# A change to a kernel

A Trainium2 kernel in Tile. Each change is traced through the code before it is run; then its result is given, and at the end why.

## The inputs

The reference program's inputs, by name, type and shape:

~~~text
x: float32 [6250, 256]
src: int32 [100000]
dst: int32 [100000]
edge_weight: float32 [100000]
L0_mix_Wqkv: float32 [768, 256]
L0_mix_bqkv: float32 [768]
L0_mix_Wproj: float32 [256, 256]
L0_mix_bproj: float32 [256]
L0_mix_temperature: float32 [1, 8, 1, 1]
L0_ffn_gate_w: float32 [256, 16]
L0_ffn_gate_b: float32 [16]
L0_ffn_w1: float32 [16, 256, 512]
L0_ffn_b1: float32 [16, 512]
L0_ffn_w2: float32 [16, 512, 256]
L0_ffn_b2: float32 [16, 256]
L0_ffn_gamma: float32 [256]
L0_ffn_beta: float32 [256]
~~~

## The kernel

This version passes the check below. Parts that the changes do not touch are left out, as marked.

~~~python
from contextlib import ExitStack
import concourse.bass as bass
import concourse.tile as tile
from concourse import mybir
from concourse.bass import ds
from concourse.masks import make_identity
from concourse._compat import with_exitstack
F32 = mybir.dt.float32
BF16 = mybir.dt.bfloat16
I32 = mybir.dt.int32
U32 = mybir.dt.uint32
AF = mybir.ActivationFunctionType
ALU = mybir.AluOpType
AX = mybir.AxisListType
PSUM = bass.MemoryType.PSUM
DRAM = bass.MemoryType.DRAM
P = 128
LN_EPS = 1e-5
NORM_EPS = 1e-12
GRP = 4
COLS = 8
RUN = 32
SUB = 18
def n_chunks(items, bins):
    return (items + bins * (P - 1)) // P
@with_exitstack
def gps_kernel(ctx: ExitStack, tc: tile.TileContext, x, src, dst, ew, wqkvT, bqkv, wprojT, bproj,
               temp, gate_w, gate_b, wpack, b2, gamma, beta, out):
    nc = tc.nc
    N, C = x.shape
    H = temp.shape[1]
    D = C // H
    NE = gate_w.shape[1]
    ROW = wpack.shape[1]
    KC = C // P
    FF = next(f for f in range(P, 8192, P) if KC * f + (f // P) * C + f // P == ROW)
    NF = FF // P
    EP, EC = src.shape
    NT = (N + P - 1) // P
    CHM = n_chunks(2 * N, NE)
    SCALE = float(D) ** 0.25
    ND = D // 2 + 1
    NQ = ND * D
    FW = NQ + D + 1
    HH = P // D
    NF2 = H // HH
    FPC = P // D
    NJ = (ND - 1) // FPC
    MAIN = (ND - 1) * D
    TAIL = FW - MAIN
    KG0 = NF2 * TAIL
    KS0 = KG0 + NF2 * P
    HD = D // 2
    assert MAIN == 512 and NJ * FPC == ND - 1 and KS0 + NF2 <= 512
    NS = EC // COLS
    HC = COLS // 2
    LIST = SUB * P
    BROW = LIST + RUN
    NROW = 2 * NT * BROW + P * RUN
    assert EC == NS * COLS and NT <= 64 and EP < P and EP > 96 and N < 2 ** 13
    assert C == KC * P and HH * D == P and NF2 == KC and GRP * P == 512
    def rows_of(t):
        return min(P, N - t * P)
    groups = [list(range(g, min(g + GRP, NT))) for g in range(0, NT, GRP)]
    def rows_dma(eng, dram, sb, g, store):
        full = [t for t in g if rows_of(t) == P]
        if full:
            d = dram[full[0] * P:(full[-1] + 1) * P, :].rearrange("(t p) c -> p t c", p=P)
            s = sb[:, :len(full), :]
            eng.dma_start(d, s) if store else eng.dma_start(s, d)
        for t in g:
            r = rows_of(t)
            if r < P:
                d, s = dram[t * P:t * P + r, :], sb[:r, t - g[0], :]
                eng.dma_start(d, s) if store else eng.dma_start(s, d)
    const = ctx.enter_context(tc.tile_pool(name="const", bufs=1))
    dram = ctx.enter_context(tc.tile_pool(name="dram", bufs=1, space=DRAM))
    big = ctx.enter_context(tc.tile_pool(name="big", bufs=1))
    xn_d = dram.tile([N, C], F32, name="xn_d")
    xb_d = dram.tile([NT * P, C], F32, name="xb_d")
    es_d = [dram.tile([2 * NROW], F32, name=f"es{i}_d") for i in range(2)]
    ln_d = dram.tile([1 + NT * P, C], F32, name="ln_d")
    ys_d = dram.tile([1 + 2 * NT * P + P, C], F32, name="ys_d")
    WROW = ROW + C
    wp_d = dram.tile([NE * P, WROW], F32, name="wp_d")
    hold = big.tile([P, GRP * len(groups), C], F32, name="hold")
    acc = big.tile([P, NT, C], F32, name="acc")
    def early(o, dtype=F32):
        return acc.rearrange("p t c -> p (t c)")[:, o * EC:(o + 1) * EC].bitcast(dtype)
# ... lines 90 to 93 left out
    ident = const.tile([P, P], F32, name="ident")
    make_identity(nc, ident)
    ones = const.tile([P, P], F32, name="ones")
    nc.vector.memset(ones, 1.0)
    before = const.tile([P, P], F32, name="before")
    nc.gpsimd.affine_select(out=before, in_=ones, pattern=[[1, P]], base=0, channel_multiplier=-1,
                            compare_op=ALU.is_gt, fill=0.0)
    iota = const.tile([P, P], F32, name="iota")
    nc.gpsimd.iota(iota, pattern=[[1, P]], base=0, channel_multiplier=0,
                   allow_small_or_imprecise_dtypes=True)
    pidx = const.tile([P, 1], F32, name="pidx")
    nc.gpsimd.iota(pidx, pattern=[[0, 1]], base=0, channel_multiplier=1,
                   allow_small_or_imprecise_dtypes=True)
    zeros = const.tile([P, 512], F32, name="zeros")
# ... lines 108 to 111 left out
    wp = const.tile([P, KC, C], F32, name="wp")
    nc.sync.dma_start(wp, wprojT.rearrange("(k p) f -> p k f", p=P))
    gw = const.tile([P, KC, NE], F32, name="gw")
    nc.sync.dma_start(gw, gate_w.rearrange("(k p) f -> p k f", p=P))
    def row_bcast(v, n, name, t=None):
        if t is None:
            t = const.tile([P, n], F32, name=name)
        nc.sync.dma_start(t, bass.AP(tensor=v.tensor, offset=v.offset, ap=[[0, P], [1, n]]))
        return t
# ... lines 121 to 125 left out
    fac = const.tile([P, 2, H], F32, name="fac")
# ... lines 127 to 129 left out
    eps = const.tile([P, 2, H], F32, name="eps")
    nc.vector.memset(eps[:, 0], NORM_EPS / SCALE)
    nc.vector.memset(eps[:, 1], NORM_EPS)
    NTE = NT + (-NT) % GRP
    ohall = const.tile([P, NTE, 2, NE], BF16, name="ohall")
    nc.gpsimd.memset(ohall, 0.0)
    rankm = const.tile([P, NT, 2], F32, name="rankm")
    nc.vector.memset(rankm, 0.0)
    top = const.tile([P, NT, 2], F32, name="top")
    nc.vector.memset(top, 0.0)
    WBUF = 3
    assert WBUF < CHM <= 512
    widx = const.tile([P, CHM], I32, name="widx")
    gidx = const.tile([P, CHM], I32, name="gidx")
    sidx = const.tile([P, CHM], I32, name="sidx")
    jidx = const.tile([P, CHM], F32, name="jidx")
    nc.gpsimd.iota(jidx, pattern=[[1, CHM]], base=0, channel_multiplier=0,
                   allow_small_or_imprecise_dtypes=True)
    entry = const.tile([P, 2 * NT], F32, name="entry")
    nc.gpsimd.iota(entry, pattern=[[1, 2 * NT]], base=1, channel_multiplier=2 * NT,
                   allow_small_or_imprecise_dtypes=True)
    spill = const.tile([P, 1], F32, name="spill")
    nc.gpsimd.iota(spill, pattern=[[0, 1]], base=1 + 2 * NT * P, channel_multiplier=1,
                   allow_small_or_imprecise_dtypes=True)
    beforeb = const.tile([P, P], BF16, name="beforeb")
    nc.vector.tensor_copy(beforeb, before)
    onesb = const.tile([P, P], BF16, name="onesb")
    nc.vector.memset(onesb, 1.0)
    ctr = const.tile([P, D + D], F32, name="ctr")
# ... lines 159 to 162 left out
    pair = const.tile([P, ND - 1, D], F32, name="pair")
    c0 = ctr[:, :]
    nc.vector.tensor_tensor(
        pair, bass.AP(tensor=c0.tensor, offset=c0.offset, ap=[c0.ap[0], [0, ND - 1], [1, D]]),
        bass.AP(tensor=c0.tensor, offset=c0.offset, ap=[c0.ap[0], [1, ND - 1], [1, D]]), op=ALU.add)
# ... lines 168 to 170 left out
    half = const.tile([P, HH, HD], F32, name="half")
    nc.vector.tensor_add(half, idv[:, :, :HD], idv[:, :, HD:])
    headof = const.tile([P, HH], F32, name="headof")
    nc.vector.tensor_reduce(headof, idv, AX.X, ALU.add)
    headof2 = const.tile([P, HH], F32, name="headof2")
    nc.vector.tensor_reduce(headof2, ident.rearrange("p (a h c) -> p h a c", h=HH, c=HD), AX.XY, ALU.add)
    blk1 = const.tile([P, HH, D], F32, name="blk1")
    nc.vector.tensor_copy(blk1, headof[:, :, None].to_broadcast([P, HH, D]))
    s4 = const.tile([P, 1], F32, name="s4")
    nc.vector.memset(s4, SCALE ** 4)
    qT = [hold[:, GRP * g:GRP * (g + 1), :].rearrange("p t c -> p (t c)")
          .rearrange("p (k n) -> p k n", k=KC) for g in range(len(groups))]
    wsq = const.tile([P, NF2, NJ, P], F32, name="wsq")
    wtl = const.tile([NF2 * HH * HD, NF2, P], F32, name="wtl")
    wlin = const.tile([P, NF2, P], F32, name="wlin")
    wden = const.tile([P, NF2, P], F32, name="wden")
    wcol = const.tile([P, 2, NF2], F32, name="wcol")
    def inv_std(pool, var, w):
        s = pool.tile([P, GRP], F32, name="std", bufs=2)
        nc.vector.tensor_scalar(s[:, :w], var, LN_EPS, None, op0=ALU.add)
        nc.scalar.activation(s[:, :w], s[:, :w], AF.Sqrt)
        nc.vector.reciprocal(s[:, :w], s[:, :w])
        return s
    def stats(mv, i, src_ap, r, pool):
        st = pool.tile([P, 6], F32, name="bst", bufs=3)
        nc.vector.bn_stats(st[:r], src_ap)
        nc.vector.bn_aggr(mv[:r, i, :], st[:r])
    def transposed(pool, ps_pool, src_ap, r, name, ps_name):
        ps = ps_pool.tile([P, KC, P], F32, name=ps_name)
        for k in range(KC):
            nc.tensor.transpose(ps[:, k, :r], src_ap[:, k * P:(k + 1) * P], ident[:r, :r])
        t = pool.tile([P, KC, P], F32, name=name, bufs=2)
        nc.scalar.copy(t[:, :, :r], ps[:, :, :r])
        return t
    def features(pool, ext, h0, r):
        f = pool.tile([P, HH, FW], F32, name="feat", tag="feat", bufs=2)
# ... lines 207 to 219 left out
    edge = nodes.enter_context(tc.tile_pool(name="edge", bufs=1))
    pgn = nodes.enter_context(tc.tile_pool(name="pgnn", bufs=1, space=PSUM))
    dsti = edge.tile([P, NT, SUB], I32, name="dsti")
    lane = edge.tile([P, NT, SUB], F32, name="lane")
    wedge = edge.tile([P, NT, SUB], F32, name="wedge")
    okf = edge.tile([P, 1], F32, name="okf")
    flag = edge.tile([1, 1], I32, name="flag")
    per = 2 * NROW // P
    assert NROW * 2 == per * P
    for e in es_d:
        v = e.rearrange("(p n) -> p n", p=P)
        for o in range(0, per, 2048):
            n = min(2048, per - o)
            z = bass.AP(tensor=zeros.tensor, offset=zeros.offset,
                        ap=[zeros.ap[0], [0, n // 512], [1, 512]]) if n % 512 == 0 else None
            if z is not None:
                nc.scalar.dma_start(v[:, o:o + n].rearrange("p (a b) -> p a b", b=512), z)
            else:
                for q in range(o, o + n, 512):
                    m = min(512, o + n - q)
                    nc.scalar.dma_start(v[:, q:q + m], zeros[:, :m])
    srt = ExitStack()
    sp = srt.enter_context(tc.tile_pool(name="sort", bufs=1))
    spp = srt.enter_context(tc.tile_pool(name="sort_p", bufs=1, space=PSUM))
    if rows_of(NT - 1) < P:
        nc.sync.dma_start(xb_d[N:NT * P, :], zeros[:NT * P - N, :C])
    nc.sync.dma_start(ln_d[0:1, :], zeros[:1, :C])
    if rows_of(NT - 1) < P:
        r0 = rows_of(NT - 1)
        nc.sync.dma_start(ln_d[1:, :].rearrange("(p t) c -> p t c", t=NT)[r0:, NT - 1, :],
                          zeros[:P - r0, :C])
    binf = sp.tile([P, EC], F32, name="binf")
    rec = sp.tile([P, EC, 2], F32, name="rec")
# ... lines 253 to 260 left out
    rank = sp.tile([P, EC], F32, name="rank")
    pick = sp.tile([P, NS + 1], BF16, name="pick")
    isrow = sp.tile([P, 1], F32, name="isrow")
    nc.vector.tensor_scalar(isrow, pidx, float(EP), None, op0=ALU.is_equal)
    nc.vector.tensor_copy(pick, isrow.to_broadcast([P, NS + 1]))
    live = sp.tile([P, 1], F32, name="live")
    base = sp.tile([P, 1], F32, name="base")
    upper = sp.tile([P, 1], F32, name="upper")
    spare = sp.tile([P, 1], F32, name="spare")
    nc.vector.tensor_scalar(upper, pidx, 64.0, None, op0=ALU.is_ge)
    nc.vector.scalar_tensor_tensor(spare, upper, -64.0, pidx, op0=ALU.mult, op1=ALU.add)
    nc.vector.tensor_scalar(live, spare, float(NT), None, op0=ALU.is_lt)
    nc.vector.scalar_tensor_tensor(base, upper, float(NT), spare, op0=ALU.mult, op1=ALU.add)
    nc.vector.tensor_scalar(base, base, float(BROW), None, op0=ALU.mult)
# ... lines 275 to 281 left out
    room = sp.tile([P, 1], F32, name="room")
    nc.vector.memset(room, float(LIST))
    OHB = 5
    ohs, ohfs, crows = [], [], []
    for i in range(OHB):
        ohs.append(sp.tile([P, COLS * NT + 16], BF16, name=f"oh{i}"))
        ohfs.append(sp.tile([P, COLS * NT + 16], F32, name=f"ohf{i}"))
        crows.append(sp.tile([P, 2, 64], BF16, name=f"crow{i}"))
        nc.gpsimd.memset(ohfs[i], 0.0)
        nc.gpsimd.memset(crows[i], 0.0)
    cum = spp.tile([P, 512], F32, name="cum")
    nc.tensor.matmul(cum, ones, zeros, start=True, stop=False, skip_group_check=True)
    rks, crs, ros, runs, idxs = {}, {}, {}, {}, {}
    def hot(s):
        oh = ohs[s % OHB]
        nc.vector.tensor_tensor(
            oh[:EP, :COLS * NT].rearrange("p (c b) -> p c b", b=NT),
            iota[:EP, None, :NT].to_broadcast([EP, COLS, NT]),
            binf[:EP, s * COLS:(s + 1) * COLS, None].to_broadcast([EP, COLS, NT]), op=ALU.is_equal)
        nc.scalar.copy(ohfs[s % OHB][:EP, :COLS * NT], oh[:EP, :COLS * NT])
        rk = spp.tile([P, COLS, NT], F32, name="rk", bufs=2)
        ohc = oh[:EP, :COLS * NT].rearrange("p (c b) -> p c b", b=NT)
        nc.tensor.matmul(rk, beforeb[:EP, :], ohc, start=True, stop=False, skip_group_check=True)
        for h in range(2):
            c0 = h * HC
            for k in range(1, HC):
                nc.tensor.matmul(rk[:, c0 + k:c0 + HC, :], onesb[:EP, :], ohc[:, c0:c0 + HC - k, :],
                                 start=False, stop=k == HC - 1, skip_group_check=True)
        rks[s] = rk
    def counts(s):
        crow = crows[s % OHB]
        nc.scalar.copy(crow[96:, :, :NT],
                       rks[s][96:].rearrange("p (h c) b -> p h c b", h=2)[:, :, HC - 1, :])
        for lo, h, o in ((0, 0, 1), (0, 1, 1), (64, 0, 0), (64, 1, 1)):
            nc.tensor.matmul(cum[lo:lo + 64, s + o:NS + 1], crow[96:, h, :], pick[96:, s + o:], start=False,
                             stop=False, skip_group_check=True)
    def place(s):
        rk, oh = rks.pop(s), ohs[s % OHB]
        prod = sp.tile([P, COLS, NT], F32, name="prod", bufs=2)
        nc.vector.tensor_tensor(prod[:EP], rk[:EP],
                                oh[:EP, :COLS * NT].rearrange("p (c b) -> p c b", b=NT), op=ALU.mult)
        rs = rank[:EP, s * COLS:(s + 1) * COLS]
        nc.vector.tensor_reduce(rs, prod[:EP], AX.X, ALU.add)
        ohr = sp.tile([P, COLS, RUN], F32, name="ohr", bufs=2)
        nc.vector.tensor_tensor(ohr[:EP], iota[:EP, None, :RUN].to_broadcast([EP, COLS, RUN]),
                                rs[:, :, None].to_broadcast([EP, COLS, RUN]), op=ALU.is_equal)
        cr = sp.tile([P, COLS, RUN, 2], F32, name="cr", bufs=3)
        nc.gpsimd.tensor_tensor(cr[:EP], ohr[:EP, :, :, None].to_broadcast([EP, COLS, RUN, 2]),
                                rec[:EP, s * COLS:(s + 1) * COLS, None, :]
                                .to_broadcast([EP, COLS, RUN, 2]), op=ALU.mult)
        crs[s] = cr
    def collect(s):
        cr, ohf = crs.pop(s), ohfs[s % OHB]
        ro = spp.tile([P, 2 * RUN], F32, name="ro", bufs=2)
        for c in range(HC):
            for h in range(2):
                k = h * HC + c
                nc.tensor.matmul(ro[64 * h:64 * h + 64], ohf[:EP, k * NT:k * NT + 64],
                                 cr[:EP, k].rearrange("p r f -> p (r f)"), start=c == 0, stop=c == HC - 1,
                                 skip_group_check=True)
        ros[s] = ro
    def evict(s):
        run = sp.tile([P, 2 * RUN], F32, name="run", bufs=4)
        nc.scalar.copy(run, ros.pop(s))
        idx = sp.tile([P, 1], I32, name="idx", bufs=4)
        left = sp.tile([P, 1], F32, name="left", bufs=4)
        nc.scalar.activation(left, cum[:, s:s + 1], AF.Relu, scale=-1.0, bias=room)
        nc.scalar.activation(idx, left, AF.Identity, scale=live, bias=base)
        runs[s], idxs[s] = run, idx
    def scatter(s):
        e = es_d[s % 2]
        nc.gpsimd.indirect_dma_start(
            out=e.rearrange("(n k) -> n k", k=2 * RUN),
            out_offset=bass.IndirectOffsetOnAxis(ap=idxs.pop(s), axis=1), in_=runs.pop(s), in_offset=None)
    lns = {}
    def norm_load(g):
        xg = sp.tile([P, GRP, C], F32, name="xl", bufs=2)
        rows_dma(nc.sync, x, xg, g, False)
        mv = sp.tile([P, GRP, 2], F32, name="mvl", bufs=2)
        if rows_of(g[-1]) < P:
            nc.vector.memset(mv, 1.0)
        lns[g[0]] = xg, mv
    def norm_stats(t):
        xg, mv = lns[t - t % GRP]
        stats(mv, t % GRP, xg[:rows_of(t), t % GRP, :], rows_of(t), sp)
    def norm_out(g):
        xg, mv = lns.pop(g[0])
        rows_dma(nc.sync, xb_d, xg, g, True)
        rstd = inv_std(sp, mv[:, :len(g), 1], len(g))
        nb = sp.tile([P, GRP], F32, name="nb", bufs=2)
        nc.vector.scalar_tensor_tensor(nb[:, :len(g)], mv[:, :len(g), 0], -1.0, rstd[:, :len(g)],
                                       op0=ALU.mult, op1=ALU.mult)
        xo = sp.tile([P, GRP, C], F32, name="xo", bufs=2)
        for i, t in enumerate(g):
            r = rows_of(t)
            nc.scalar.activation(xo[:r, i, :], xg[:r, i, :], AF.Identity, scale=rstd[:r, i:i + 1],
                                 bias=nb[:r, i:i + 1])
        rows_dma(nc.sync, xn_d, xo, g, True)
    with tc.manual_schedule():
        norm_load(groups[0])
        for s in range(NS + 5):
            if 0 <= s - 2 < NS:
                counts(s - 2)
            if 0 <= s - 3 < NS:
                collect(s - 3)
            if 0 <= s - 4 < NS:
                evict(s - 4)
            if 0 <= s - 5:
                scatter(s - 5)
            if 0 <= s - 2 < NS:
                place(s - 2)
            if s < NS:
                hot(s)
            if s % 2 == 0 and s // 2 < NT:
                t = s // 2
                if t % GRP == 0 and t // GRP + 1 < len(groups):
                    norm_load(groups[t // GRP + 1])
                norm_stats(t)
                if t == groups[t // GRP][-1]:
                    norm_out(groups[t // GRP])
        bad = sp.tile([P, 2], F32, name="bad")
        nc.vector.memset(bad, 0.0)
        top1 = sp.tile([P, 1], F32, name="top1")
        nc.vector.tensor_reduce(top1[:EP], rank[:EP], AX.X, ALU.max)
        nc.vector.tensor_scalar(bad[:EP, 0:1], top1[:EP], float(RUN), None, op0=ALU.is_ge)
        nc.vector.tensor_scalar(bad[:NT, 1:2], cum[:NT, NS:NS + 1], float(LIST), None, op0=ALU.is_gt)
        nbad = spp.tile([P, 2], F32, name="nbad")
        nc.tensor.matmul(nbad, ones, bad, start=True, stop=True)
        nc.vector.tensor_reduce(okf, nbad, AX.X, ALU.add)
        nc.vector.tensor_scalar(flag, okf[0:1], 0.0, None, op0=ALU.is_gt)
        nc.vector.tensor_scalar(okf, okf, 0.0, None, op0=ALU.is_equal)
    srt.close()
    gp = nodes.enter_context(tc.tile_pool(name="gnn", bufs=1))
    def unpack(b0, n):
        parts = []
        for e in es_d:
            for h in range(2):
                t = gp.tile([P, 7, SUB, 2], F32, name="part", bufs=4)
                nc.sync.dma_start(t[:, :n], bass.AP(
                    tensor=e.tensor, offset=e.offset + (h * NT + b0) * BROW * 2,
                    ap=[[2 * SUB, P], [2 * BROW, n], [1, 2 * SUB]]))
                parts.append(t)
        for a, c in ((0, 1), (2, 3), (0, 2)):
            nc.vector.tensor_add(parts[a][:, :n], parts[a][:, :n], parts[c][:, :n])
        r, s = parts[0][:, :n], slice(b0, b0 + n)
        both = gp.tile([P, 7, SUB], I32, name="both", bufs=2)
# ... lines 428 to 432 left out
    fv = nc.values_load(flag[0:1, 0:1], min_val=0, max_val=1,
                        skip_runtime_bounds_check_because="it is 0 or 1")
    with tc.If(fv > 0):
        with tc.tile_pool(name="all", bufs=1) as ap_, tc.tile_pool(name="all_p", bufs=1, space=PSUM) as app:
            s0 = ap_.tile([P, EC], I32, name="s0")
            d0 = ap_.tile([P, EC], I32, name="d0")
            w0 = ap_.tile([P, EC], F32, name="w0")
            f0 = ap_.tile([P, EC], F32, name="f0")
            nc.sync.dma_start(s0[:EP], src)
            nc.sync.dma_start(d0[:EP], dst)
            nc.sync.dma_start(w0[:EP], ew)
            nc.vector.tensor_copy(f0[:EP], s0[:EP])
            fsum = ap_.tile([P, C], F32, name="fsum")
            fcol = ap_.tile([P, 2, COLS], F32, name="fcol")
            icol = ap_.tile([P, COLS], I32, name="icol")
            with tc.For_i(0, NT, 1) as fb:
                nc.sync.dma_start(fsum, xb_d[ds(fb * P, P), :])
                with tc.For_i(0, EC, COLS) as fc:
                    nc.vector.tensor_copy(icol[:EP], d0[:EP, ds(fc, COLS)])
                    nc.vector.tensor_copy(fcol[:EP, 0], f0[:EP, ds(fc, COLS)])
                    nc.vector.tensor_copy(fcol[:EP, 1], w0[:EP, ds(fc, COLS)])
                    fp_ = app.tile([P, C], F32, name="fp_")
                    for k in range(COLS):
                        fm = ap_.tile([P, C], F32, name="fm", bufs=2)
                        nc.gpsimd.indirect_dma_start(
                            out=fm[:EP], out_offset=None, in_=xn_d,
                            in_offset=bass.IndirectOffsetOnAxis(ap=icol[:EP, k:k + 1], axis=0))
                        fs = ap_.tile([P, P], F32, name="fs", bufs=2)
                        nc.vector.tensor_scalar(fs[:EP], iota[:EP], fcol[:EP, 0, k:k + 1],
                                                fcol[:EP, 1, k:k + 1], op0=ALU.is_equal, op1=ALU.mult)
                        nc.tensor.matmul(fp_, fs[:EP], fm[:EP], start=k == 0, stop=k == COLS - 1)
                    nc.vector.tensor_add(fsum, fsum, fp_)
                nc.sync.dma_start(xb_d[ds(fb * P, P), :], fsum)
                nc.vector.tensor_scalar(f0[:EP], f0[:EP], -float(P), None, op0=ALU.add)
    CHE = NT * SUB
# ... lines 468 to 470 left out
    def fetch(j):
        b, o = divmod(j, SUB)
        m = gp.tile([P, C], F32, name="msg", bufs=10)
        nc.gpsimd.indirect_dma_start(
            out=m, out_offset=None, in_=xn_d,
            in_offset=bass.IndirectOffsetOnAxis(ap=dsti[:, b, o:o + 1], axis=0))
        s = gp.tile([P, P], F32, name="sel", bufs=10)
        nc.vector.tensor_scalar(s, iota, lane[:, b, o:o + 1], wedge[:, b, o:o + 1], op0=ALU.is_equal,
                                op1=ALU.mult)
        msgs[j] = m, s
    def seg(n, ahead=8):
        state["owed"] += n
        while state["owed"] > 0:
# ... lines 484 to 495 left out
            if o == 0:
                state["ps"] = pgn.tile([P, C], F32, name="agg")
# ... lines 498 to 504 left out
    work = sums.enter_context(tc.tile_pool(name="work1", bufs=2))
    pgs = ExitStack()
    pgm = pgs.enter_context(tc.tile_pool(name="pa", bufs=1, space=PSUM))
    gram = pgm.tile([P, NF2 + 1, 512], F32, name="gram")
# ... lines 509 to 512 left out
    def qkv_load(g):
        xa = work.tile([P, GRP, C], F32, name="xa", bufs=2)
        rows_dma(nc.sync, xn_d, xa, g, False)
        xas[g[0]] = xa
    def qkv(t):
# ... lines 518 to 521 left out
        o = pgm.tile([P, 2, 512], F32, name="qkv")
# ... lines 523 to 529 left out
    def gram_tile(t, n):
        r, gi, i = rows_of(t), t // GRP, t % GRP
        o = qkvs.pop(t)
        qk = work.tile([P, 2 * H, D], F32, name="qk")
        nc.vector.tensor_add(qk[:r].rearrange("p h d -> p (h d)"), o[:r, 0, :2 * C], bq[:r, :2 * C])
        sq = work.tile([P, 2 * H, D], F32, name="sq", bufs=1)
        nc.scalar.activation(sq[:r], qk[:r], AF.Square)
        vt = work.tile([P, C], F32, name="vt")
        nc.vector.tensor_add(vt[:r], o[:r, 1, :C], bq[:r, 2 * C:])
        seg(1)
        if t + 1 < NT:
            qkv(t + 1)
        nrm = work.tile([P, 2 * H], F32, name="nrm")
        nc.vector.tensor_reduce(nrm[:r], sq[:r], AX.X, ALU.add)
        nc.scalar.activation(nrm[:r], nrm[:r], AF.Sqrt)
        seg(3)
        nc.vector.tensor_tensor(nrm[:r], nrm[:r], eps[:r].rearrange("p a h -> p (a h)"), op=ALU.max)
        nc.vector.reciprocal(nrm[:r], nrm[:r])
        nc.vector.tensor_mul(nrm[:r], nrm[:r], fac[:r].rearrange("p a h -> p (a h)"))
        ext = work.tile([P, H, D + D // 2], F32, name="ext")
        nc.vector.tensor_mul(ext[:r, :, :D], qk[:r, H:, :], nrm[:r, H:, None].to_broadcast([r, H, D]))
        nc.scalar.copy(ext[:r, :, D:], ext[:r, :, :D // 2])
        kn = work.tile([P, C], F32, name="kn")
        nc.scalar.copy(kn[:r].rearrange("p (h d) -> p h d", d=D), ext[:r, :, :D])
        qn = work.tile([P, H, D], F32, name="qn")
        nc.vector.tensor_mul(qn[:r], qk[:r, :H, :], nrm[:r, :H, None].to_broadcast([r, H, D]))
        last = t == NT - 1
        for hf in range(NF2):
            f = features(work, ext, hf * HH, r)
            if hf == 0:
                tp = pgm.tile([P, KC, P], F32, name="tp")
                for k in range(KC):
                    nc.tensor.transpose(tp[:, k, :r], qn[:r].rearrange("p h d -> p (h d)")
                                        [:, k * P:(k + 1) * P], ident[:r, :r])
                nc.scalar.copy(qT[gi][:, :, i * P:i * P + r], tp[:, :, :r])
            seg((n - 4) // 2 if hf == 0 else n - 4 - (n - 4) // 2)
            kh = kn[:r, hf * P:(hf + 1) * P]
            nc.tensor.matmul(gram[:, NF2, KG0 + hf * P:KG0 + (hf + 1) * P], kh, kh,
                             start=False, stop=last, skip_group_check=True)
            nc.tensor.matmul(gram[:, NF2, KS0 + hf:KS0 + hf + 1], kh, ones[:r, :1],
                             start=False, stop=last, skip_group_check=True)
            for c0, c1, b, o in ((0, MAIN, hf, 0), (MAIN, FW, NF2, hf * TAIL)):
                for h in range(HH):
                    nc.tensor.matmul(gram[h * D:(h + 1) * D, b, o:o + c1 - c0],
                                     vt[:r, hf * P + h * D:hf * P + (h + 1) * D],
                                     f[:r, h, c0:c1], start=False, stop=last,
                                     skip_group_check=True)
    with tc.manual_schedule():
        qkv_load(groups[0])
        qkv(0)
        for t in range(NT):
            if t % 3 == 1 and t // 3 < NE:
                e = t // 3
                nc.sync.dma_start(wp_d[e * P:(e + 1) * P, :ROW], wpack[e * P:(e + 1) * P, :])
                nc.sync.dma_start(wp_d[e * P:(e + 1) * P, ROW:],
                                  bass.AP(tensor=b2.tensor, offset=b2.offset + e * C, ap=[[0, P], [1, C]]))
            gram_tile(t, 8)
    sums.close()
    sums = ExitStack()
    work = sums.enter_context(tc.tile_pool(name="workw", bufs=1))
    gsum = work.tile([P, NF2 + 1, 512], F32, name="gsum")
    nc.scalar.copy(gsum, gram)
    pgs.close()
    with tc.tile_pool(name="pw", bufs=2, space=PSUM) as pw:
        conv = work.tile([P, NJ, D], F32, name="conv", bufs=1)
        for j in range(NJ):
            ps = pw.tile([P, P], F32, name="wps")
# ... lines 597 to 599 left out
        convt = work.tile([D, D], F32, name="convt", bufs=1)
        nc.vector.tensor_add(convt, ctr[:D, :D], ctr[:D, HD:HD + D])
        nc.vector.tensor_scalar(convt, convt, -0.5, None, op0=ALU.mult)
        spread = work.tile([TAIL, 2 * P], F32, name="spread", bufs=1)
# ... lines 604 to 609 left out
        def masked(o, ps, by, f):
            n = o.shape[0]
            nc.vector.scalar_tensor_tensor(
                o.rearrange("p (h c) -> p h c", c=D), ps.rearrange("p (h c) -> p h c", c=D), f,
                by[:n, :, None].to_broadcast([n, HH, D]), op0=ALU.mult, op1=ALU.mult)
        for hf in range(NF2):
            gT = work.tile([P, NJ + 1, P], F32, name="gT", bufs=1)
            for j in range(NJ):
                ps = pw.tile([P, P], F32, name="wps")
                nc.tensor.transpose(ps, gsum[:, hf, j * P:(j + 1) * P], ident)
                nc.scalar.copy(gT[:, j, :], ps)
            ps = pw.tile([P, P], F32, name="wps")
# ... lines 622 to 624 left out
            ps = pw.tile([P, P], F32, name="wps")
# ... lines 626 to 629 left out
            ps = pw.tile([P, P], F32, name="wps")
            nc.tensor.matmul(ps, spread[:, :P], gT[:TAIL, NJ, :], start=True, stop=True)
            masked(wtl[:, hf, :], ps, headof2, 0.5 / N)
            ps = pw.tile([P, P], F32, name="wps")
# ... lines 634 to 643 left out
    work = mixs.enter_context(tc.tile_pool(name="work3", bufs=2))
    pb = mixs.enter_context(tc.tile_pool(name="pb", bufs=1, space=PSUM))
    xbs = {}
    def base_load(gi):
        if gi < len(groups):
            xg = work.tile([P, GRP, C], F32, name="xg", bufs=2)
            g = groups[gi]
            nc.sync.dma_start(xg[:, :len(g), :], xb_d[g[0] * P:(g[-1] + 1) * P, :]
                              .rearrange("(t p) c -> p t c", p=P))
            xbs[gi] = xg
    def square(ps, w):
        sq = work.tile([P, 512], F32, name="sqf", bufs=10)
        nc.scalar.activation(sq[:, :w], ps[:, :w], AF.Square)
        return sq
    def start_group(gi):
        g = groups[gi]
        w = sum(rows_of(t) for t in g)
        ps = pb.tile([P, 512], F32, name="fp", bufs=4)
        for hf in range(NF2):
            nc.tensor.matmul(ps[hf * HH * HD:(hf + 1) * HH * HD, :w], half.rearrange("p h c -> p (h c)"),
                             qT[gi][:, hf, :w], start=True, stop=True)
        return dict(gi=gi, g=g, w=w, q=qT[gi], tail=square(ps, w), qf={}, rec={}, y={},
                    oT=work.tile([P, KC, 512], F32, name="oT"))
    def sums_of(G, hf, j):
        w, out = G["w"], []
        for h in range(HH):
            ps = pb.tile([P, 512], F32, name="fp", bufs=4)
            nc.tensor.matmul(ps[:, :w], pairf[h * D:(h + 1) * D, j * P:(j + 1) * P],
                             G["q"][h * D:(h + 1) * D, hf, :w], start=True, stop=True)
            out.append(square(ps, w))
        return out
    def apply(G, hf, j, f):
        w = G["w"]
        if j == 0:
            y = G["y"][hf] = pb.tile([P, 512], F32, name="y")
# ... lines 679 to 690 left out
    def forms(G, hf):
        w = G["w"]
        den = pb.tile([P, 512], F32, name="den")
        nc.tensor.matmul(den[:, :w], wden[:, hf, :], G["q"][:, hf, :w], start=True, stop=True)
        t = G["qf"][hf] = work.tile([P, 512], F32, name="qf")
        nc.vector.scalar_tensor_tensor(t[:, :w], den[:, :w], wcol[:, 1, hf:hf + 1],
                                       G["q"][:, hf, :w], op0=ALU.add, op1=ALU.mult)
    def inverse(G, hf):
        w = G["w"]
        den = pb.tile([P, 512], F32, name="den")
        nc.tensor.matmul(den[:, :w], blk1.rearrange("p h c -> p (h c)"), G["qf"][hf][:, :w], start=True,
                         stop=True)
        t = G["rec"][hf] = work.tile([P, 512], F32, name="rec")
        nc.scalar.activation(t[:, :w], den[:, :w], AF.Identity, bias=s4)
        for c in range(0, w, P):
            nc.vector.reciprocal(t[:, c:min(c + P, w)], t[:, c:min(c + P, w)])
    def project(G, i):
        t = G["g"][i]
        r, xg = rows_of(t), xbs[G["gi"]]
        pj = pb.tile([P, C], F32, name="pj", tag="den")
# ... lines 711 to 716 left out
        if i == 0:
            G["mv"] = work.tile([P, GRP, 2], F32, name="mv")
# ... lines 719 to 722 left out
    tots = [const.tile([P, NE], F32, name="tot0")]
    nc.vector.memset(tots[0], 0.0)
    def gate(G):
        g, n, mv = G["g"], len(G["g"]), G["mv"]
        rstd = work.tile([P, GRP], F32, name="rstd")
# ... lines 728 to 731 left out
        nb = work.tile([P, GRP], F32, name="nb")
        nc.vector.scalar_tensor_tensor(nb[:, :n], mv[:, :n, 0], -1.0, rstd[:, :n], op0=ALU.mult,
                                       op1=ALU.mult)
        i8 = work.tile([P, GRP, 8], U32, name="i8")
        def normed(i):
            r, t = rows_of(g[i]), g[i]
            nc.scalar.activation(acc[:r, t, :], hold[:r, t, :], AF.Identity, scale=rstd[:r, i:i + 1],
                                 bias=nb[:r, i:i + 1])
        yield
        normed(0)
        for i, t in enumerate(g):
            r = rows_of(t)
            yield
            tp = pb.tile([P, KC, P], F32, name="tp", tag="gt")
            for k in range(KC):
                nc.tensor.transpose(tp[:, k, :r], acc[:r, t, k * P:(k + 1) * P], ident[:r, :r])
            xT = work.tile([P, KC, P], F32, name="xT", bufs=1)
# ... lines 749 to 757 left out
            lg = pb.tile([P, NE], F32, name="lg", tag="gt")
            for k in range(KC):
                nc.tensor.matmul(lg[:r], xT[:, k, :r], gw[:, k, :], start=k == 0, stop=k == KC - 1)
            ls = work.tile([P, NE], F32, name="ls")
            nc.vector.tensor_add(ls[:r], lg[:r], gb[:r])
            m8 = work.tile([P, 8], F32, name="m8")
# ... lines 764 to 767 left out
        i2 = work.tile([P, GRP, 2], F32, name="i2")
# ... lines 769 to 777 left out
        rk = pb.tile([P, 2 * GRP + 1, NE], F32, name="rk", tag="gt")
        oh = ohall.rearrange("p t k e -> p (t k) e")[:, 2 * g[0]:, :]
# ... lines 780 to 785 left out
        rt = work.tile([P, 2 * GRP + 1, NE], F32, name="rt", bufs=1)
        yield
        tot = const.tile([P, NE], F32, name=f"tot{len(tots)}")
# ... lines 789 to 796 left out
    def tick():
        while gates:
            try:
                next(gates[0])
                return True
            except StopIteration:
                gates.pop(0)
        return False
    with tc.manual_schedule():
# ... lines 806 to 808 left out
        for gi in range(len(groups)):
            G = start_group(gi)
# ... lines 811 to 843 left out
    NTP = 2 * NT
    with tc.tile_pool(name="list", bufs=1) as lp, tc.tile_pool(name="list_p", bufs=1, space=PSUM) as lpp, \
            tc.manual_schedule():
        nci = lp.tile([P, NE], I32, name="nci")
        nc.vector.tensor_scalar(nci, tots[-1], float(P - 1), None, op0=ALU.add)
        nc.vector.tensor_scalar(nci, nci, 7, None, op0=ALU.logical_shift_right)
        nchunk = lp.tile([P, NE], F32, name="nchunk")
        nc.vector.tensor_copy(nchunk, nci)
        cend = lp.tile([P, NE], F32, name="cend")
        nc.vector.tensor_tensor_scan(cend, nchunk, zeros[:, :NE], 0.0, op0=ALU.add, op1=ALU.add)
        base = lp.tile([P, NE], F32, name="base")
        nc.vector.tensor_sub(base, cend, nchunk)
        nc.vector.tensor_scalar(base, base, float(P), 1.0, op0=ALU.mult, op1=ALU.add)
        ob = lp.tile([P, NTP, NE], F32, name="ob")
        nc.vector.tensor_tensor(ob, ohall[:, :NT].rearrange("p t k e -> p (t k) e"),
                                base[:, None, :].to_broadcast([P, NTP, NE]), op=ALU.mult)
        slot = lp.tile([P, NTP], F32, name="slot")
        nc.vector.tensor_reduce(slot, ob, AX.X, ALU.add)
        sloti = lp.tile([P, NTP], I32, name="sloti")
        nc.vector.scalar_tensor_tensor(sloti, slot, -1.0, rankm.rearrange("p t k -> p (t k)"),
                                       op0=ALU.add, op1=ALU.add)
        hl = lp.tile([P, 2, NTP], I32, name="hl")
        nc.vector.tensor_scalar(hl[:, 0], sloti, 7, None, op0=ALU.logical_shift_right)
        nc.vector.tensor_scalar(hl[:, 1], sloti, P - 1, None, op0=ALU.bitwise_and)
        hlf = lp.tile([P, 2, NTP], F32, name="hlf")
        nc.vector.tensor_copy(hlf, hl)
        pl = lpp.tile([P, CHM], F32, name="pl")
        BAT = 14
        for c0 in range(0, NTP, BAT):
            w = min(BAT, NTP - c0)
            hi1 = lp.tile([P, BAT, CHM], F32, name="hi1", bufs=2)
            nc.vector.tensor_tensor(hi1[:, :w], jidx[:, None, :].to_broadcast([P, w, CHM]),
                                    hlf[:, 0, c0:c0 + w, None].to_broadcast([P, w, CHM]), op=ALU.is_equal)
            lo1 = lp.tile([P, BAT, P], F32, name="lo1", bufs=2)
# ... lines 878 to 887 left out
            if c0 == 0:
                ge = lp.tile([P, CHM, NE], F32, name="ge")
                nc.vector.tensor_tensor(ge, jidx[:, :, None].to_broadcast([P, CHM, NE]),
                                        cend[:, None, :].to_broadcast([P, CHM, NE]), op=ALU.is_ge)
                ef = lp.tile([P, CHM], F32, name="ef")
# ... lines 893 to 895 left out
                same = lp.tile([P, CHM], F32, name="same")
# ... lines 897 to 902 left out
        none = lp.tile([P, CHM], F32, name="none")
        nc.vector.tensor_scalar(none, pl, 0.0, spill, op0=ALU.is_equal, op1=ALU.mult)
        nc.vector.tensor_tensor(sidx, none, pl, op=ALU.add)
    with tc.tile_pool(name="moe", bufs=3) as mp, tc.tile_pool(name="pm", bufs=2, space=PSUM) as pm, \
# ... lines 907 to 909 left out
        wts = [mp.tile([P, WROW], F32, name=f"wt{b}", bufs=1) for b in range(WBUF)]
        xcs, xTs, hTs, ycs = {}, {}, {}, {}
        def weights(j):
            nc.gpsimd.indirect_dma_start(
                out=wts[j % WBUF], out_offset=None, in_=wp_d,
                in_offset=bass.IndirectOffsetOnAxis(ap=widx[:, j:j + 1], axis=0),
                bounds_check=NE * P - 1, oob_is_err=False)
        def tokens(j):
            xcs[j] = mp.tile([P, C], F32, name="xc", bufs=8)
            nc.gpsimd.indirect_dma_start(
                out=xcs[j], out_offset=None, in_=ln_d,
                in_offset=bass.IndirectOffsetOnAxis(ap=gidx[:, j:j + 1], axis=0))
        def turn(j, k):
            if k == 0:
                xTs[j] = pm.tile([P, KC, P], F32, name="tp"), mp.tile([P, KC, P], F32, name="xcT")
            ps, t = xTs[j]
            nc.tensor.transpose(ps[:, k, :], xcs[j][:, k * P:(k + 1) * P], ident)
            if k == KC - 1:
                nc.scalar.copy(t, ps)
        def hidden(j, f):
            wt, xT = wts[j % WBUF], xTs[j][1]
            if f == 0:
                hTs[j] = mp.tile([P, NF, P], F32, name="hT", bufs=2)
            ph = pm.tile([P, P], F32, name="ph", bufs=4)
            for k in range(KC):
                nc.tensor.matmul(ph, wt[:, k * FF + f * P:k * FF + (f + 1) * P], xT[:, k, :], start=k == 0,
                                 stop=k == KC - 1)
            nc.scalar.activation(hTs[j][:, f, :], ph, AF.Relu, bias=wt[:, B1 + f:B1 + f + 1])
        def result(j, f):
            wt, hT = wts[j % WBUF], hTs[j]
            if f == 0:
                ycs[j] = pm.tile([P, C], F32, name="py"), mp.tile([P, C], F32, name="yc", bufs=4)
                nc.vector.tensor_add(xcs[j], xcs[j], wt[:, ROW:])
            py, yc = ycs[j]
            nc.tensor.matmul(py, hT[:, f, :], wt[:, W2 + f * C:W2 + (f + 1) * C], start=f == 0,
                             stop=f == NF - 1)
            if f == NF - 1:
                nc.vector.tensor_add(yc, py, xcs.pop(j))
                xTs.pop(j), hTs.pop(j)
        def back(j):
            nc.gpsimd.indirect_dma_start(
                out=ys_d, out_offset=bass.IndirectOffsetOnAxis(ap=sidx[:, j:j + 1], axis=0),
                in_=ycs.pop(j)[1], in_offset=None)
# ... lines 953 to 981 left out
    with tc.tile_pool(name="fin", bufs=2) as fp, tc.manual_schedule():
        ys = ys_d[1:1 + 2 * NT * P, :].rearrange("(p t k) c -> p t k c", t=NT, k=2)
        loads, outs = {}, {}
        def load(gi):
            g = groups[gi]
            y = loads[gi] = fp.tile([P, GRP, 2, C], F32, name="y2", bufs=4)
            for i, t in enumerate(g):
                if rows_of(t) < P:
                    nc.sync.dma_start(y[:rows_of(t), i], ys[:rows_of(t), t])
            full = [t for t in g if rows_of(t) == P]
            if full:
                nc.sync.dma_start(y[:, :len(full)], ys[:, full[0]:full[-1] + 1])
        def scaled(gi):
            y = loads[gi]
            for i, t in enumerate(groups[gi]):
                r = rows_of(t)
                nc.scalar.mul(y[:r, i, 0, :], y[:r, i, 0, :], top[:r, t, 0:1])
        def combine(gi):
            g, y = groups[gi], loads.pop(gi)
            n = len(g)
            z = fp.tile([P, GRP, C], F32, name="z", bufs=6)
            mv = fp.tile([P, GRP, 2], F32, name="mv", bufs=3)
# ... lines 1004 to 1012 left out
            rstd = fp.tile([P, GRP], F32, name="rstd", bufs=3)
# ... lines 1014 to 1016 left out
        def normed(gi):
            g, (z, mv, rstd) = groups[gi], outs[gi]
            n = len(g)
            nc.vector.reciprocal(rstd[:, :n], rstd[:, :n])
            nb = fp.tile([P, GRP], F32, name="nb", bufs=3)
            nc.vector.scalar_tensor_tensor(nb[:, :n], mv[:, :n, 0], -1.0, rstd[:, :n], op0=ALU.mult,
                                           op1=ALU.mult)
            for i, t in enumerate(g):
                r = rows_of(t)
                nc.scalar.activation(z[:r, i, :], z[:r, i, :], AF.Identity, scale=rstd[:r, i:i + 1],
                                     bias=nb[:r, i:i + 1])
                nc.gpsimd.tensor_tensor(z[:r, i, :], z[:r, i, :], gam[:r], op=ALU.mult)
        def finish(gi):
            g, z = groups[gi], outs.pop(gi)[0]
            n, r = len(g), rows_of(g[-1])
            for a, b, r in [(0, n, P)] if r == P else [(0, n - 1, P), (n - 1, n, r)]:
                if a < b:
                    nc.vector.tensor_add(z[:r, a:b, :], z[:r, a:b, :], hold[:r, g[a]:g[b - 1] + 1, :])
            rows_dma(nc.sync, out, z, g, True)
# ... lines 1036 to 1049 left out
def _edge_shape(n):
    p = next(p for p in range(P, 0, -1) if n % p == 0)
    return p, n // p
def kernel(x, src, dst, edge_weight, L0_mix_Wqkv, L0_mix_bqkv, L0_mix_Wproj, L0_mix_bproj,
# ... lines 1054 to 1077 left out
    for name, v in ins:
        v = np.ascontiguousarray(v)
        arrays[f"in_{name}"] = v
        args.append(nc.dram_tensor(f"in_{name}", v.shape, mybir.dt.from_np(v.dtype),
                                   kind="ExternalInput").ap())
    args.append(nc.dram_tensor("out_0", a["x"].shape, F32, kind="ExternalOutput").ap())
# ... lines 1084 to 1088 left out
~~~

## The check

Each version is built for the chip and then run in the instruction-level simulator with its race detector on. The run must end, and the outputs must be finite and agree with the reference within bounds. A version can fail by a data race, a semaphore race, a deadlock, NaN or inf, wrong values, a read of memory that it has not written, or a refusal by the build. The simulator fills memory that was never written with NaN and refuses most reads of bytes that still belong to an earlier tile. Tile gives a tile its slot at its first write; tiles of one tag take their slots in the order in which the code first writes them, while other ready work may be reordered; a deadlock over slots is found when the kernel is built.

## Change 1, to the kernel above

~~~diff
--- before.py
+++ after.py
@@ -185,12 +185,6 @@
     wlin = const.tile([P, NF2, P], F32, name="wlin")
     wden = const.tile([P, NF2, P], F32, name="wden")
     wcol = const.tile([P, 2, NF2], F32, name="wcol")
-    def inv_std(pool, var, w):
-        s = pool.tile([P, GRP], F32, name="std", bufs=2)
-        nc.vector.tensor_scalar(s[:, :w], var, LN_EPS, None, op0=ALU.add)
-        nc.scalar.activation(s[:, :w], s[:, :w], AF.Sqrt)
-        nc.vector.reciprocal(s[:, :w], s[:, :w])
-        return s
     def stats(mv, i, src_ap, r, pool):
         st = pool.tile([P, 6], F32, name="bst", bufs=3)
         nc.vector.bn_stats(st[:r], src_ap)
@@ -233,11 +227,11 @@
             z = bass.AP(tensor=zeros.tensor, offset=zeros.offset,
                         ap=[zeros.ap[0], [0, n // 512], [1, 512]]) if n % 512 == 0 else None
             if z is not None:
-                nc.scalar.dma_start(v[:, o:o + n].rearrange("p (a b) -> p a b", b=512), z)
+                nc.gpsimd.dma_start(v[:, o:o + n].rearrange("p (a b) -> p a b", b=512), z)
             else:
                 for q in range(o, o + n, 512):
                     m = min(512, o + n - q)
-                    nc.scalar.dma_start(v[:, q:q + m], zeros[:, :m])
+                    nc.gpsimd.dma_start(v[:, q:q + m], zeros[:, :m])
     srt = ExitStack()
     sp = srt.enter_context(tc.tile_pool(name="sort", bufs=1))
     spp = srt.enter_context(tc.tile_pool(name="sort_p", bufs=1, space=PSUM))
@@ -298,7 +292,6 @@
             oh[:EP, :COLS * NT].rearrange("p (c b) -> p c b", b=NT),
             iota[:EP, None, :NT].to_broadcast([EP, COLS, NT]),
             binf[:EP, s * COLS:(s + 1) * COLS, None].to_broadcast([EP, COLS, NT]), op=ALU.is_equal)
-        nc.scalar.copy(ohfs[s % OHB][:EP, :COLS * NT], oh[:EP, :COLS * NT])
         rk = spp.tile([P, COLS, NT], F32, name="rk", bufs=2)
         ohc = oh[:EP, :COLS * NT].rearrange("p (c b) -> p c b", b=NT)
         nc.tensor.matmul(rk, beforeb[:EP, :], ohc, start=True, stop=False, skip_group_check=True)
@@ -308,6 +301,8 @@
                 nc.tensor.matmul(rk[:, c0 + k:c0 + HC, :], onesb[:EP, :], ohc[:, c0:c0 + HC - k, :],
                                  start=False, stop=k == HC - 1, skip_group_check=True)
         rks[s] = rk
+    def cast(s):
+        nc.scalar.copy(ohfs[s % OHB][:EP, :COLS * NT], ohs[s % OHB][:EP, :COLS * NT])
     def counts(s):
         crow = crows[s % OHB]
         nc.scalar.copy(crow[96:, :, :NT],
@@ -355,9 +350,9 @@
             out_offset=bass.IndirectOffsetOnAxis(ap=idxs.pop(s), axis=1), in_=runs.pop(s), in_offset=None)
     lns = {}
     def norm_load(g):
-        xg = sp.tile([P, GRP, C], F32, name="xl", bufs=2)
+        xg = sp.tile([P, GRP, C], F32, name="xl", bufs=3)
         rows_dma(nc.sync, x, xg, g, False)
-        mv = sp.tile([P, GRP, 2], F32, name="mvl", bufs=2)
+        mv = sp.tile([P, GRP, 2], F32, name="mvl", bufs=3)
         if rows_of(g[-1]) < P:
             nc.vector.memset(mv, 1.0)
         lns[g[0]] = xg, mv
@@ -366,22 +361,39 @@
         stats(mv, t % GRP, xg[:rows_of(t), t % GRP, :], rows_of(t), sp)
     def norm_out(g):
         xg, mv = lns.pop(g[0])
+        n = len(g)
         rows_dma(nc.sync, xb_d, xg, g, True)
-        rstd = inv_std(sp, mv[:, :len(g), 1], len(g))
+        std = sp.tile([P, GRP], F32, name="std", bufs=2)
+        nc.vector.tensor_scalar(std[:, :n], mv[:, :n, 1], LN_EPS, None, op0=ALU.add)
+        yield
+        nc.scalar.activation(std[:, :n], std[:, :n], AF.Sqrt)
+        yield
+        nc.vector.reciprocal(std[:, :n], std[:, :n])
         nb = sp.tile([P, GRP], F32, name="nb", bufs=2)
-        nc.vector.scalar_tensor_tensor(nb[:, :len(g)], mv[:, :len(g), 0], -1.0, rstd[:, :len(g)],
-                                       op0=ALU.mult, op1=ALU.mult)
+        nc.vector.scalar_tensor_tensor(nb[:, :n], mv[:, :n, 0], -1.0, std[:, :n], op0=ALU.mult,
+                                       op1=ALU.mult)
         xo = sp.tile([P, GRP, C], F32, name="xo", bufs=2)
         for i, t in enumerate(g):
+            yield
             r = rows_of(t)
-            nc.scalar.activation(xo[:r, i, :], xg[:r, i, :], AF.Identity, scale=rstd[:r, i:i + 1],
+            nc.scalar.activation(xo[:r, i, :], xg[:r, i, :], AF.Identity, scale=std[:r, i:i + 1],
                                  bias=nb[:r, i:i + 1])
         rows_dma(nc.sync, xn_d, xo, g, True)
+    pieces = []
+    def piece():
+        while pieces:
+            try:
+                next(pieces[0])
+                return
+            except StopIteration:
+                pieces.pop(0)
     with tc.manual_schedule():
         norm_load(groups[0])
         for s in range(NS + 5):
             if 0 <= s - 2 < NS:
                 counts(s - 2)
+            if 0 <= s - 1 < NS:
+                cast(s - 1)
             if 0 <= s - 3 < NS:
                 collect(s - 3)
             if 0 <= s - 4 < NS:
@@ -392,13 +404,16 @@
                 place(s - 2)
             if s < NS:
                 hot(s)
+            piece()
             if s % 2 == 0 and s // 2 < NT:
                 t = s // 2
                 if t % GRP == 0 and t // GRP + 1 < len(groups):
                     norm_load(groups[t // GRP + 1])
                 norm_stats(t)
                 if t == groups[t // GRP][-1]:
-                    norm_out(groups[t // GRP])
+                    pieces.append(norm_out(groups[t // GRP]))
+        while pieces:
+            piece()
         bad = sp.tile([P, 2], F32, name="bad")
         nc.vector.memset(bad, 0.0)
         top1 = sp.tile([P, 1], F32, name="top1")
@@ -430,40 +445,6 @@
         nc.vector.tensor_scalar(both[:, :n], both[:, :n], P - 1, None, op0=ALU.bitwise_and)
         nc.vector.tensor_copy(lane[:, s, :], both[:, :n])
         nc.vector.tensor_scalar(wedge[:, s, :], r[:, :, :, 1], okf, None, op0=ALU.mult)
-    fv = nc.values_load(flag[0:1, 0:1], min_val=0, max_val=1,
-                        skip_runtime_bounds_check_because="it is 0 or 1")
-    with tc.If(fv > 0):
-        with tc.tile_pool(name="all", bufs=1) as ap_, tc.tile_pool(name="all_p", bufs=1, space=PSUM) as app:
-            s0 = ap_.tile([P, EC], I32, name="s0")
-            d0 = ap_.tile([P, EC], I32, name="d0")
-            w0 = ap_.tile([P, EC], F32, name="w0")
-            f0 = ap_.tile([P, EC], F32, name="f0")
-            nc.sync.dma_start(s0[:EP], src)
-            nc.sync.dma_start(d0[:EP], dst)
-            nc.sync.dma_start(w0[:EP], ew)
-            nc.vector.tensor_copy(f0[:EP], s0[:EP])
-            fsum = ap_.tile([P, C], F32, name="fsum")
-            fcol = ap_.tile([P, 2, COLS], F32, name="fcol")
-            icol = ap_.tile([P, COLS], I32, name="icol")
-            with tc.For_i(0, NT, 1) as fb:
-                nc.sync.dma_start(fsum, xb_d[ds(fb * P, P), :])
-                with tc.For_i(0, EC, COLS) as fc:
-                    nc.vector.tensor_copy(icol[:EP], d0[:EP, ds(fc, COLS)])
-                    nc.vector.tensor_copy(fcol[:EP, 0], f0[:EP, ds(fc, COLS)])
-                    nc.vector.tensor_copy(fcol[:EP, 1], w0[:EP, ds(fc, COLS)])
-                    fp_ = app.tile([P, C], F32, name="fp_")
-                    for k in range(COLS):
-                        fm = ap_.tile([P, C], F32, name="fm", bufs=2)
-                        nc.gpsimd.indirect_dma_start(
-                            out=fm[:EP], out_offset=None, in_=xn_d,
-                            in_offset=bass.IndirectOffsetOnAxis(ap=icol[:EP, k:k + 1], axis=0))
-                        fs = ap_.tile([P, P], F32, name="fs", bufs=2)
-                        nc.vector.tensor_scalar(fs[:EP], iota[:EP], fcol[:EP, 0, k:k + 1],
-                                                fcol[:EP, 1, k:k + 1], op0=ALU.is_equal, op1=ALU.mult)
-                        nc.tensor.matmul(fp_, fs[:EP], fm[:EP], start=k == 0, stop=k == COLS - 1)
-                    nc.vector.tensor_add(fsum, fsum, fp_)
-                nc.sync.dma_start(xb_d[ds(fb * P, P), :], fsum)
-                nc.vector.tensor_scalar(f0[:EP], f0[:EP], -float(P), None, op0=ALU.add)
     CHE = NT * SUB
     state = dict(f=0, a=0, ps=None, dve=False, owed=0)
     msgs, sels = {}, {}
@@ -585,6 +566,40 @@
                                   bass.AP(tensor=b2.tensor, offset=b2.offset + e * C, ap=[[0, P], [1, C]]))
             gram_tile(t, 8)
     sums.close()
+    fv = nc.values_load(flag[0:1, 0:1], min_val=0, max_val=1,
+                        skip_runtime_bounds_check_because="it is 0 or 1")
+    with tc.If(fv > 0):
+        with tc.tile_pool(name="all", bufs=1) as ap_, tc.tile_pool(name="all_p", bufs=1, space=PSUM) as app:
+            s0 = ap_.tile([P, EC], I32, name="s0")
+            d0 = ap_.tile([P, EC], I32, name="d0")
+            w0 = ap_.tile([P, EC], F32, name="w0")
+            f0 = ap_.tile([P, EC], F32, name="f0")
+            nc.sync.dma_start(s0[:EP], src)
+            nc.sync.dma_start(d0[:EP], dst)
+            nc.sync.dma_start(w0[:EP], ew)
+            nc.vector.tensor_copy(f0[:EP], s0[:EP])
+            fsum = ap_.tile([P, C], F32, name="fsum")
+            fcol = ap_.tile([P, 2, COLS], F32, name="fcol")
+            icol = ap_.tile([P, COLS], I32, name="icol")
+            with tc.For_i(0, NT, 1) as fb:
+                nc.sync.dma_start(fsum, xb_d[ds(fb * P, P), :])
+                with tc.For_i(0, EC, COLS) as fc:
+                    nc.vector.tensor_copy(icol[:EP], d0[:EP, ds(fc, COLS)])
+                    nc.vector.tensor_copy(fcol[:EP, 0], f0[:EP, ds(fc, COLS)])
+                    nc.vector.tensor_copy(fcol[:EP, 1], w0[:EP, ds(fc, COLS)])
+                    fp_ = app.tile([P, C], F32, name="fp_")
+                    for k in range(COLS):
+                        fm = ap_.tile([P, C], F32, name="fm", bufs=2)
+                        nc.gpsimd.indirect_dma_start(
+                            out=fm[:EP], out_offset=None, in_=xn_d,
+                            in_offset=bass.IndirectOffsetOnAxis(ap=icol[:EP, k:k + 1], axis=0))
+                        fs = ap_.tile([P, P], F32, name="fs", bufs=2)
+                        nc.vector.tensor_scalar(fs[:EP], iota[:EP], fcol[:EP, 0, k:k + 1],
+                                                fcol[:EP, 1, k:k + 1], op0=ALU.is_equal, op1=ALU.mult)
+                        nc.tensor.matmul(fp_, fs[:EP], fm[:EP], start=k == 0, stop=k == COLS - 1)
+                    nc.vector.tensor_add(fsum, fsum, fp_)
+                nc.sync.dma_start(xb_d[ds(fb * P, P), :], fsum)
+                nc.vector.tensor_scalar(f0[:EP], f0[:EP], -float(P), None, op0=ALU.add)
     sums = ExitStack()
     work = sums.enter_context(tc.tile_pool(name="workw", bufs=1))
     gsum = work.tile([P, NF2 + 1, 512], F32, name="gsum")
~~~

### Trace

1. The hunks in order.
(a) `inv_std` is deleted (pool tag `std`).
(b) The zero fill of `es_d` moves from `nc.scalar.dma_start` to `nc.gpsimd.dma_start`.
(c) The copy `oh` to `ohf` leaves `hot(s)` and becomes `cast(s)`.
(d) `xl` and `mvl` go from 2 to 3 buffers.
(e) `norm_out` becomes a generator with its own `std` tile. `pieces` and `piece()` are new.
(f) The loop calls `cast(s - 1)`, `piece()` and `pieces.append(...)`, and a drain loop follows.
(g) The `tc.If(fv > 0)` block moves from before the message phase to after `sums.close()`. It takes pools `all` and `all_p` (PSUM tag `fp_`) along.

2. Does any caller of `inv_std` survive? The printed caller is the old `norm_out`, now replaced by `tensor_scalar`, `Sqrt` and `reciprocal` on `std`. `gate` and `combine` allocate their own `rstd` tiles: `rstd = work.tile([P, GRP], ...)` and `rstd = fp.tile(...)`. Neither takes a tile from a helper in its printed part. No printed name is left dangling.

3. Sizes. `MAIN == 512` with `MAIN = (D // 2) * D` gives D = 32, so HH = 4, ND - 1 = 16 and NJ = 4. `o[:r, 0, :2 * C]` fits a 512-wide row and `NF2 == KC`. The line `KS0 + NF2 <= 512` has TAIL = 545 + 32 - 545 + 33 - 0 in doubtful arithmetic.
Corrected: NQ = 17·32 = 544, FW = 544 + 33 = 577, TAIL = 65. With KC = 2 (C = 256), KG0 = 130, KS0 = 386, and 388 <= 512 holds.

4. Zero fill on the Pool queue. The writes `v[:, o:o + n]` come from `zeros`, an SBUF tile, at equal dtype, so the transfer is an ordinary software-generated copy. The source repeats through step 0, and the destination names each element once.
The later writer of those bytes is `scatter(s)`, an `indirect_dma_start` on the same queue. The Trainium skill's DMA page says that two DMAs through one queue are not ordered in their writes, so queue order closes nothing here. What orders them is that `es_d` entries are DRAM pool tiles. Their write-after-write dependency is tracked and a wait on the fill's completion is generated. The scatter's `out=e.rearrange(...)` names the whole tile, so it overlaps every fill.

5. `cast`. Trip s = 0: `hot(0)` writes `ohs[0]`. Trip 1: `cast(0)` reads `ohs[0]` and writes `ohfs[0]`, then `hot(1)`. Trip 3: `collect(0)` reads `ohfs[0]`. Trip 5: `hot(5)` rewrites `ohs[0]`. Trip 6: `cast(5)` rewrites `ohfs[0]`, three trips after its last reader.
Middle trip s = 20: `cast(19)` uses slot 4, `collect(17)` slot 2, `place(18)` slot 3 and `hot(20)` slot 0. All differ.
Last: at s = NS, `cast(NS - 1)` runs, and `collect(NS - 1)` runs at NS + 2. The range ends at NS + 4, so every s is cast once.
Columns past `COLS * NT` keep the zeros of `nc.gpsimd.memset(ohfs[i], 0.0)`, so the 64-wide reads of `collect` meet written bytes.

6. Could the move leave ACT waiting in a circle? At trip s, ACT holds `counts(s - 2)`'s copy, `cast(s - 1)`, then `evict(s - 4)`. `cast(s - 1)` needs only the DVE compare from `hot(s - 1)`, issued one trip earlier. `collect(s - 3)` on PE needs `cast(s - 3)`, from trip s - 2. Every dependency points backwards in the written order.

7. The generator. For group g, the last tile 4g + 3 has its statistics at s = 8g + 6, and the append follows. `piece()` stands before that point in the trip, so the first step comes at 8g + 7: pop of `lns`, store of `xb_d`, and `std`. Sqrt comes at 8g + 8. Reciprocal and `nb` come at 8g + 9, stopping at the loop's first yield. The four normalisations come at 8g + 10 to 8g + 13, the last followed by the `xn_d` store.
For g = 0 that is s = 7 to 13, and for g = 1 s = 15 to 21, so generators do not pile up. Finishing raises StopIteration inside `piece()`, which pops it. For a short last group the bounds use n. `mv` was set by `memset(mv, 1.0)`, so partial rows of `mv[:, :n, 1]` are written.

8. Are three buffers enough? `norm_load` for group g runs at 8(g - 1). Group 3's load at s = 16 takes group 0's slot, whose last reader was issued at s = 13. With two, group 2's load at s = 8 would precede those reads, which explains the third. `std`, `nb` and `xo` with two slots each see one group live at a time. The drain `while pieces: piece()` precedes `srt.close()`, so the last group reaches `xn_d` before the pool ends and before `qkv_load` is written.

9. SBUF growth of `sort`: one `xl` slot is 4·256·4 = 4096 bytes per partition, plus 32 bytes for `mvl`. Several tiles are unseen, so no total can be formed. This stays a modest risk.

10. The moved `If`: inputs. `flag` is in `edge` and `iota` in `const`; `xn_d` and `xb_d` are in `dram`. `nodes`, which holds `edge`, is not closed in the printed lines before the block. `values_load` now reads `flag` after the message phase, with no printed write in between.

11. The moved `If`: values. Formerly `xb_d` got the fallback sums before `seg`. `unpack` scales `wedge` by `okf`, so on fallback the main path contributes zero. `seg`'s store is left out. The reader `base_load` comes much later and reads `xb_d`. Adding into `xb_d` before or after a zero contribution gives the same sum, and the tracked DRAM tile orders the stores.

12. The moved `If`: PSUM. `pgs` stays open until after `gsum`. Printed tags: `gram` is 3·512 floats, so 3 banks; `qkv` is 2; `tp` is [P, 2, 128], padded to 1; `agg` is 1. That makes 7, and `fp_` is the eighth and last bank. A further tag in the partly hidden `qkv` would exceed 8. `transposed` takes a `ps_name`, and `tp` has the very shape it allocates, so sharing is plausible but unseen. On the printed lines it fits exactly. `fp_` has a bank to itself, so its `start` clears no bits of `gram`; the Trainium skill's PSUM page confines that clearing to one bank.

13. The moved `If`: SBUF. `work1` is released by `sums.close()` first, so `all` meets the same outer pools as before, and `workw` opens only after.

14. Weighing. No printed line leads to a race, a stale read or a cycle. The riskiest new access is `fp_` beside the open `pa` pool, closed by the printed count 3 + 2 + 1 + 1 + 1 = 8. Next is the extra `xl` slot. If the version fails, a refusal for space is the likeliest form. The forecast is that it passes.

Verdict before the run: it passes the check (chance of passing: 69 in 100).

### Result

The version passed the check. It also gave the right result on a Trainium2 chip.

## Why change 1 passed

A near version deadlocked:

~~~text
DeadlockException: Deadlock detected!
Tile mvl_3669 (needed by I-4021, InstBNStatsAggregate from kernel.py::191) is waiting for a slot of tag 'mvl' (without tag= or offset=, a tile's tag is its name) of pool 'sort' (bufs=2); all of that tag's slots are held by mvl_3321, mvl_4017.
If the tiles on a line above must be live at the same time, raise bufs= for their tag or give some of them another tag.
  line 1099, in kernel: with tile.TileContext(nc) as tc:
~~~

From that version to this one:

~~~diff
--- before.py
+++ after.py
@@ -353,5 +353,5 @@
         xg = sp.tile([P, GRP, C], F32, name="xl", bufs=3)
         rows_dma(nc.sync, x, xg, g, False)
-        mv = sp.tile([P, GRP, 2], F32, name="mvl", bufs=2)
+        mv = sp.tile([P, GRP, 2], F32, name="mvl", bufs=3)
         if rows_of(g[-1]) < P:
             nc.vector.memset(mv, 1.0)
~~~

`mvl` is the tag that the message names. `norm_load(g)` writes `mv` itself only when `rows_of(g[-1]) < P`: `nc.vector.memset(mv, 1.0)`. Other groups first write `mv` in `norm_stats`. In trip s = 8(G - 1), with G the partial last group, `norm_load` of G stands before `norm_stats` of G - 1's first tile, so G takes a slot before G - 1 does. Group G - 2 still holds one: `norm_out` is now split by yields, and its last read of `mv`, the `nb` line, comes at 8(G - 2) + 9, one trip later. Three tiles are live.

The near version had two slots. Its message has `InstBNStatsAggregate` waiting for `mvl_3669` while `mvl_3321` and `mvl_4017` hold both: likely G - 1, G - 2 and G, since 4017 lies just below I-4021. The read that frees G - 2 follows that aggregate on the Vector engine, in the written order that `tc.manual_schedule()` keeps, so the wait closes on itself. `bufs=3` on `mvl` is the only line that differs.

In the former kernel `norm_out` ran whole at 8(G - 2) + 6, so G - 2 was finished before G's memset and two slots sufficed. That a slot is taken at the first write comes from the check's text; that it is held until the last reader agrees with the message.

The trace in hindsight. Step 8 asked the right question and explained the third `xl` slot: group 2's load at s = 8 precedes group 0's reads up to s = 13. It never traced `mvl`, whose first writes run G - 2, G, G - 1 because of the memset, so the deadlock that `bufs=3` prevents went unseen. Step 14 named `fp_` as riskiest instead.

C = 256 in steps 3, 9 and 12 comes from the printed inputs. Step 6's "needs only the DVE compare" leaves out that `cast(s - 1)` must also wait for `collect(s - 6)` to have read the same `ohfs` slot; that dependency points backwards too. Step 7's "generators do not pile up" holds for full groups only; a last group under four tiles is queued before its predecessor finishes, harmlessly, since `std` is taken only when a generator starts.

Steps 11 and 12 rest on left-out lines; the pass settles the bank and SBUF space doubts.

To carry over. When a step that reads a pooled tile is spread over later trips, recount the live tiles of each tag at every first write, and look for a conditional early write, such as a memset for a partial group, that takes a slot ahead of its predecessor.
